# A change to a kernel

A Trainium2 kernel in raw Bass. Each change is traced through the code before it is run; then its result is given, and at the end why.

## The kernel

This version passes the check below. Parts that the changes do not touch are left out, as marked.

~~~python
import math
from contextlib import ExitStack
import numpy as np
import concourse.bass as bass
from concourse import mybir
F32 = mybir.dt.float32
F16 = mybir.dt.float16
BF16 = mybir.dt.bfloat16
U8 = mybir.dt.uint8
ALU = mybir.AluOpType
ACT = mybir.ActivationFunctionType
AX = mybir.AxisListType
P = 128
B, S, D = 8, 256, 512
TT = S // P
KD = D // P
E = 2048
KE = E // P
NTILES = B * TT
PAIRS = B // 2
HC, HW = 32, 8
CH = 1024
LN_SCALE = 2048.0
NORM = 32768.0
LN_EPS = 1e-5
NEG = -1e30
class Chain:
    def __init__(self, eng, sem):
        self.eng, self.sem, self.total, self.at = eng, sem, 0, None
    def step(self, ins):
        self.total += 1
        ins.then_inc(self.sem, 1)
        return ins
    def settle(self):
        value = self.total if self.at is None else self.at + (self.total - self.start)
        self.eng.wait_ge(self.sem, value)
    def link(self, ins):
        self.step(ins)
        self.settle()
    def enter(self, i, per, trips, first=0):
        self.start, self.per, self.trips = self.total, per, trips
        self.at = i * per + (self.start - first * per)
    def leave(self):
        assert self.total - self.start == self.per, (self.total - self.start, self.per)
        self.total = self.start + self.per * self.trips
        self.at = None
def build(nc, t):
    ctx = ExitStack()
    with ctx:
        def sb(name, shape, dt=F32):
            return ctx.enter_context(nc.sbuf_tensor(name, shape, dt))
        def sem(name):
            return ctx.enter_context(nc.semaphore(name))
        X = sb("x_stream", [P, NTILES, D])
        area_a = sb("area_a", [P, 12288])
        area_b = sb("area_b", [P, 12288])
        area_c = sb("area_c", [P, 8192])
        area_g = sb("area_g", [P, 5120])
        xn = sb("xn", [P, 2, TT, D])
        xTh = sb("xT_high", [P, 2, KD, S], F16)
        xTl = sb("xT_low", [P, 2, KD, S], F16)
        stage = sb("stage", [P, 2, CH])
        ident = sb("ident", [P, P])
        identb = sb("ident_bf", [P, P], BF16)
        ones = sb("ones", [P, P])
        stats = sb("stats", [P, TT, 6])
        mv = sb("mean_var", [P, TT, 2])
        rstd = sb("rstd", [P, TT])
        half_pow = sb("half_pow", [P, 16])
        eps_col = sb("eps_col", [P, TT])
# ... lines 71 to 76 stand in the diff
            v = area[:, byte // 4:(byte + n + 3) // 4]
            if dt != F32:
                v = v.bitcast(dt)
            if len(shape) == 2:
                v = v.rearrange("p (a b) -> p a b", a=shape[0])
            if len(shape) == 3:
                v = v.rearrange("p (a b c) -> p a b c", a=shape[0], b=shape[1])
            return v
        names = {}
        def S1(name):
            k = names.setdefault(name, len(names))
            return sc[:, k:k + 1]
        sems = {}
        def sig(name):
            if name not in sems:
                sems[name] = sem(name)
            return sems[name]
        def at(i, par, per, k):
            if i is None:
                return k
            return i * (2 * per) + (par * per + k)
        block = ctx.enter_context(nc.Block())
        vT = view(area_b, 0, [KD * B, S]).rearrange("p (k b) s -> p k b s", k=KD)
        cT = view(area_c, 0, [KD * B, S]).rearrange("p (k b) s -> p k b s", k=KD)
        kv = view(area_b, 32768, [2, KD, 512])
        ctx_nat = view(area_g, 0, [2, TT, D])
        toep = view(area_g, 8192, [2, 512])
        skip_prod = view(area_g, 12288, [TT, D])
        conv_tmp = view(area_g, 16384, [2, 512])
        skip_mat = view(area_a, 0, [TT, P])
        block_mask = view(area_a, 1024, [P])
        skip_col = view(area_a, 1536, [TT])
        def fcount(i, par, sub, n, k):
            if i is None:
                return (8 * sub + par) * n + k
            return i * (2 * n) + ((8 * sub + par) * n + k)
        def front_norm(dve, chain, i, par, sub, xi, buf):
            for t_ in range(TT):
                chain.step(nc.vector.bn_stats(stats[:, t_, :], X[:, xi * TT + t_, :]))
            chain.settle()
            dve.sem_inc(sig("stats_seen"), 1)
            for t_ in range(TT):
                nc.vector.bn_aggr(mv[:, t_, :], stats[:, t_, :]).then_inc(sig("front_stats"), 1)
            dve.wait_ge(sig("front_rstd"), fcount(i, par, sub, 1, 1))
            for t_ in range(TT):
                nc.vector.tensor_scalar(xn[:, buf, t_, :], X[:, xi * TT + t_, :], mv[:, t_, 0:1], rstd[:, t_:t_ + 1],
                                        ALU.subtract, ALU.mult).then_inc(sig("xn_ready"), 1)
        def front_rstd(pool, pchain, i, par, sub):
            pool.wait_ge(sig("front_stats"), fcount(i, par, sub, TT, TT))
            pchain.link(nc.gpsimd.tensor_tensor(rstd[:, :], mv[:, :, 1], eps_col[:, :], ALU.add))
            nc.gpsimd.tensor_tensor(rstd[:, :], rstd[:, :], half_pow[:, 0:TT], ALU.pow).then_inc(sig("front_rstd"), 1)
        def front_transpose(pe, i, par, sub, buf):
            for t_ in range(TT):
                pe.wait_ge(sig("xn_ready"), fcount(i, par, sub, TT, t_ + 1))
                pe.wait_ge(sig("front_bank_free"), fcount(i, par, sub, TT, t_ + 1))
                for k in range(KD):
                    last = nc.tensor.transpose(psum[:, 0, k * P:(k + 1) * P], xn[:, buf, t_, k * P:(k + 1) * P], ident[:, :])
                last.then_inc(sig("xT_ready"), 1)
        def front_high(act, i, par, sub, buf):
            for t_ in range(TT):
                act.wait_ge(sig("xT_ready"), fcount(i, par, sub, TT, t_ + 1))
                nc.scalar.activation(xTh[:, buf, :, t_ * P:(t_ + 1) * P], psum[:, 0, :].rearrange("p (k n) -> p k n", k=KD),
                                     ACT.Copy, scale=LN_SCALE).then_inc(sig("xT_high_ready"), 1)
        def front_low(dve, i, par, sub, buf):
            for t_ in range(TT):
                dve.wait_ge(sig("xT_high_ready"), fcount(i, par, sub - 1, TT, t_ + 1))
                nc.vector.scalar_tensor_tensor(out=xTl[:, buf, :, t_ * P:(t_ + 1) * P],
                                               in0=psum[:, 0, :].rearrange("p (k n) -> p k n", k=KD), scalar=LN_SCALE,
                                               in1=xTh[:, buf, :, t_ * P:(t_ + 1) * P], op0=ALU.mult,
                                               op1=ALU.subtract).then_inc(sig("front_bank_free"), 1)
        def front_done(pe, i, par, sub):
            pe.wait_ge(sig("front_bank_free"), fcount(i, par, sub, TT, TT + 1))
        def following(i, par):
            return i * 2 + 1 if par == 0 else ((i + 1) & 3) * 2
        plan = []
        PREP_NO = {1: 1, 3: 2, 5: 3, 6: 4}
        NORM_NO = {3: 1, 6: 2}
        def add_prep(sub, mats):
            steps = []
            m0 = len(names)
            for k, m in enumerate(mats):
                if m[2] != "sign":
                    for c in range(m[1]):
                        steps.append((len(plan) + len(steps), 1, k, c))
            n1 = len(steps)
            for k, m in enumerate(mats):
                for c in range(m[1]):
# ... lines 164 to 180 stand in the diff
                if pas == 2 and kind == "split" and not scaled:
                    act.wait_ge(sig("prep_scalars"), NORM_NO[sub])
                    scaled = True
                act.wait_ge(sig(f"stage_loaded{j % 2}"), 16 * (j // 2 + 1))
                if pas == 1:
                    nc.scalar.activation(stage[:, j % 2, :], stage[:, j % 2, :], ACT.Abs if kind == "ternary" else ACT.Square,
                                         accum_out=part[:, col:col + 1]).then_inc(sig("stage_free"), 1)
                    col += 1
                elif kind == "split":
                    nc.scalar.activation(mats[k][3][:, c * CH:(c + 1) * CH], stage[:, j % 2, :], ACT.Copy,
                                         scale=S1(f"s_{mats[k][0]}")).then_inc(sig("prep_high"), 1)
                else:
                    nc.scalar.activation(mats[k][3][:, c * CH:(c + 1) * CH], stage[:, j % 2, :], ACT.Sign).then_inc(sig("stage_free"), 1)
        def prep_dve(dve, chain, prep, sub, hi_count):
            mats, steps, n1 = prep
            if n1:
                dve.wait_ge(sig("stage_free"), steps[0][0] + n1)
                col = 0
                nm = 0
                for m in mats:
                    if m[2] != "sign":
                        chain.step(nc.vector.reduce_sum(sc[:, 80 + nm:81 + nm], part[:, col:col + m[1]], AX.X))
                        col += m[1]
                        nm += 1
                chain.settle()
                nc.vector.tensor_copy(part[:, 24:24 + nm], sc[:, 80:80 + nm]).then_inc(sig("prep_sums"), 1)
                dve.wait_ge(sig("prep_total"), PREP_NO[sub])
                chain.link(nc.vector.tensor_scalar(sc[:, 80:80 + nm], psum[:, 7, 0:nm], 1e-30, None, ALU.max))
                if mats[0][2] == "ternary":
                    for k, m in enumerate(mats):
                        n = P * CH * m[1]
                        chain.step(nc.vector.tensor_scalar(S1(f"mean_{m[0]}"), psum[:, 7, k:k + 1], 1.0 / n, None, ALU.mult))
                        chain.step(nc.vector.tensor_scalar(S1(f"up_{m[0]}"), psum[:, 7, k:k + 1], 0.5 / n, 0.5e-8, ALU.mult, ALU.add))
                        chain.step(nc.vector.tensor_scalar(S1(f"dn_{m[0]}"), psum[:, 7, k:k + 1], -0.5 / n, -0.5e-8, ALU.mult, ALU.add))
                    chain.settle()
                else:
                    nc.vector.tensor_copy(sc[:, 88:88 + nm], sc[:, 80:80 + nm]).then_inc(sig("prep_squares"), 1)
                    dve.wait_ge(sig("prep_roots"), NORM_NO[sub])
                    for k, m in enumerate(mats):
                        chain.step(nc.vector.tensor_scalar(S1(f"s_{m[0]}"), sc[:, 88 + k:89 + k], NORM, None, ALU.mult))
                        chain.step(nc.vector.scalar_tensor_tensor(out=S1(f"inv_{m[0]}"), in0=sc[:, 88 + k:89 + k], scalar=1.0 / NORM,
                                                                  in1=sc[:, 80 + k:81 + k], op0=ALU.mult, op1=ALU.mult))
                    chain.settle()
                    nc.vector.tensor_copy(part[:, 24:25], part[:, 24:25]).then_inc(sig("prep_scalars"), 1)
            for j, pas, k, c in steps:
                if pas == 1 or mats[k][2] == "sign":
                    continue
                m = mats[k]
                if m[2] == "ternary":
                    dve.wait_ge(sig(f"stage_loaded{j % 2}"), 16 * (j // 2 + 1))
                    chain.link(nc.vector.tensor_scalar(prep_tmp[:, j % 2, :], stage[:, j % 2, :], S1(f"dn_{m[0]}"), None, ALU.is_lt))
                    nc.vector.scalar_tensor_tensor(out=m[3][:, c * CH:(c + 1) * CH], in0=stage[:, j % 2, :],
                                                   scalar=S1(f"up_{m[0]}"), in1=prep_tmp[:, j % 2, :], op0=ALU.is_gt,
                                                   op1=ALU.subtract).then_inc(sig("stage_free"), 1)
                else:
                    hi_count[0] += 1
                    dve.wait_ge(sig("prep_high"), hi_count[0])
                    nc.vector.scalar_tensor_tensor(out=m[4][:, c * CH:(c + 1) * CH], in0=stage[:, j % 2, :],
                                                   scalar=S1(f"s_{m[0]}"), in1=m[3][:, c * CH:(c + 1) * CH], op0=ALU.mult,
                                                   op1=ALU.subtract).then_inc(sig("stage_free"), 1)
        def prep_pe(pe, sub, nm):
            pe.wait_ge(sig("prep_sums"), PREP_NO[sub])
            nc.tensor.matmul(psum[:, 7, 0:nm], ones[:, :], part[:, 24:24 + nm], start=True, stop=True).then_inc(sig("prep_total"), 1)
        def prep_pool(pool, sub, nm):
            pool.wait_ge(sig("prep_squares"), NORM_NO[sub])
            nc.gpsimd.tensor_tensor(sc[:, 88:88 + nm], sc[:, 88:88 + nm], half_pow[:, 0:nm], ALU.pow).then_inc(sig("prep_roots"), 1)
        prep_tmp = view(area_g, 16384, [2, CH], F16)
        def flat(area, byte, n):
            return view(area, byte, [n], F16)
        prep1 = add_prep(1, [("w0_up", 8, "ternary", flat(area_a, 0, 8192), None),
# ... lines 251 to 267 left out
        def sp_stage0(sp):
            xd = t["x"].rearrange("(n p) d -> p n d", p=P)
            for c in range(4):
                sp.dma_start(X[:, c * 4:(c + 1) * 4, :], xd[:, c * 4:(c + 1) * 4, :]).then_inc(sig("x_loaded"), 16)
# ... lines 272 to 305 left out
        def dve_stage0(dve, dc):
# ... lines 307 to 314 left out
            with dve.Fori(0, PAIRS) as i:
                dc.enter(i, 8, PAIRS)
                for par in range(2):
# ... lines 318 to 322 left out
                    for t_ in range(TT):
                        dve.wait_ge(sig("skip_ps_ready"), at(i, par, TT, t_ + 1 + TT))
                        dc.link(nc.vector.tensor_tensor(conv_tmp[:, t_, :], psum[:, 2 + t_, :], ctx_nat[:, par, t_, :], ALU.mult))
                        xt = X[:, (i * 2 + par) * TT + t_, :]
# ... lines 327 to 330 left out
            with dve.Fori(0, HC // 2) as i:
                dc.enter(i, 6, HC // 2)
                for par in range(2):
                    for m in range(KD):
                        cols = bass.ds((i * 2 + par) * HW, HW)
                        tmp = conv_tmp[:, m % 2, :]
                        dve.wait_ge(sig("y_ready"), at(i, par, KD, m + 1))
                        nc.vector.tensor_tensor(
                            tmp.rearrange("p (b i j) -> p b i j", b=B, i=HW),
                            psum[:, 4 * par + m, :].rearrange("p (b i j) -> p b i j", b=B, i=HW),
                            cT[:, m, :, cols].unsqueeze(3).broadcast_to([P, B, HW, HW]), ALU.mult).then_inc(sig("y_drained"), 1)
                        dve.wait_ge(sig("y_drained"), at(i, par, KD, m + 1 + 2 * KD))
                        r = nc.vector.reduce_sum(vT[:, m, :, cols], tmp.rearrange("p (b i j) -> p b j i", b=B, i=HW), AX.X)
                        if m == KD - 1:
                            r.then_inc(sig("conv_reduced"), 1)
                        else:
                            dc.step(r)
                dc.leave()
            for n in range(NTILES):
                dve.wait_ge(sig("conv_T"), n + 1)
                nc.vector.scalar_tensor_tensor(out=X[:, n, :], in0=psum[:, 2 + n % 4, :], scalar=gates[:, 0:1], in1=X[:, n, :],
                                               op0=ALU.mult, op1=ALU.add).then_inc(sig("conv_added"), 1)
            dve.wait_ge(sig("conv_added"), NTILES)
        def pe_stage0(pe):
            pe.wait_ge(sig("tables_ready"), 1)
            with pe.Fori(0, PAIRS) as i:
                for par in range(2):
                    front_transpose(pe, i, par, 0, par)
                    for t_ in range(TT):
                        pe.wait_ge(sig("skip_prod_ready"), at(i, par, TT, t_ + 1))
                        pe.wait_ge(sig("skip_added"), at(i, par, TT, t_ + 1 + TT))
                        nc.tensor.matmul(psum[:, 2 + t_, :], skip_mat[:, t_, :], skip_prod[:, t_, :], start=True,
                                         stop=True).then_inc(sig("skip_ps_ready"), 1)
            pe.wait_ge(sig("skip_added"), 2 * TT + TT * B)
            with pe.Fori(0, HC // 2) as i:
                for par in range(2):
                    pe.wait_ge(sig(f"toep_loaded{par}"), i * 16 + 16)
                    for m in range(KD):
                        pe.wait_ge(sig("kv_ready"), at(i, par, KD, m + 1))
                        pe.wait_ge(sig("y_drained"), at(i, par, KD, m + 1))
                        for k in range(m + 1):
                            last = nc.tensor.matmul(psum[:, 4 * par + m, :], toep[:, par, (m - k) * P:(m - k + 1) * P],
                                                    kv[:, par, k, :], start=(k == 0), stop=(k == m))
                        last.then_inc(sig("y_ready"), 1)
                    pe.wait_ge(sig("y_ready"), at(i, par, KD, KD))
                    pe.sem_inc(sig("kv_used"), 1)
            pe.wait_ge(sig("conv_reduced"), HC)
            for n in range(NTILES):
                if n >= 4:
                    pe.wait_ge(sig("conv_added"), n - 3)
                for k in range(KD):
                    last = nc.tensor.transpose(psum[:, 2 + n % 4, k * P:(k + 1) * P],
                                               vT[:, k, n // TT, (n % TT) * P:(n % TT + 1) * P], ident[:, :])
                last.then_inc(sig("conv_T"), 1)
        def act_stage0(act):
# ... lines 386 to 397 stand in the diff
            front_rstd(pool, pc, None, 0, 1)
            with pool.Fori(0, PAIRS) as i:
                pc.enter(i, 2, PAIRS)
                for par in range(2):
                    front_rstd(pool, pc, i, par + 1, 1)
                pc.leave()
        def pe_stage1(pe):
            prep_pe(pe, 1, 3)
            pe.wait_ge(sig("weights_ready"), 1)
            front_transpose(pe, None, 0, 1, 0)
            def down(i, par, j):
                for t_ in range(TT):
                    if j == 0:
                        pe.wait_ge(sig("ffn0_added"), at(i, par, TT, t_ + 1))
                    if t_ == 0:
                        pe.wait_ge(sig("hid_low_ready"), at(i, par, NJ, j + 1))
                    for k in (2 * j, 2 * j + 1):
                        for n, h in enumerate((hTh, hTl)):
                            last = nc.tensor.matmul(psum[:, 6 + t_, :], h[:, k, t_ * P:(t_ + 1) * P], w0_down[:, k, :],
                                                    start=(k == 0 and n == 0), stop=(k == KE - 1 and n == 1))
                    if j == NJ - 1:
                        last.then_inc(sig("down_ready"), 1)
            with pe.Fori(0, PAIRS) as i:
                for par in range(2):
                    front_done(pe, i, par, 1)
                    for j in range(NJ):
                        pe.wait_ge(sig("hid_ready"), at(i, par, NJ, j + 1))
                        for side, w in ((0, w0_up), (1, w0_gate)):
                            bank = 2 + 2 * (j % 2) + side
                            for m in (2 * j, 2 * j + 1):
                                out = psum[:, bank, (m % 2) * S:(m % 2 + 1) * S]
                                for k in range(KD):
                                    for n, xt in enumerate((xTh, xTl)):
                                        last = nc.tensor.matmul(out, w[:, k, m * P:(m + 1) * P], xt[:, par, k, :],
                                                                start=(k == 0 and n == 0), stop=(k == KD - 1 and n == 1))
                            last.then_inc(sig("up_gate_ready"), 1)
                        if j >= 2:
                            down(i, par, j - 2)
                        if j == 4:
                            front_transpose(pe, i, par + 1, 1, 1 - par)
# ... lines 438 to 444 stand in the diff
                for par in range(2):
                    for j in range(NJ):
                        act.wait_ge(sig("up_gate_ready"), at(i, par, 2 * NJ, 2 * j + 1))
                        nc.scalar.activation(th[:, j % 2, :], psum[:, 2 + 2 * (j % 2), :], ACT.Tanh,
                                             scale=S1("half_up")).then_inc(sig("tanh_ready"), 1)
                        if j == 4:
                            front_high(act, i, par + 1, 1, 1 - par)
                        act.wait_ge(sig("hid_ready"), at(i, par, NJ, j + 3))
                        nc.scalar.activation(hTh[:, 2 * j:2 * j + 2, :], hid[:, j % 2, :].rearrange("p (m s) -> p m s", m=2),
                                             ACT.Copy, scale=2.0 ** -26).then_inc(sig("hid_high_ready"), 1)
        def dve_stage1(dve, dc):
            prep_dve(dve, dc, prep1, 1, None)
            dc.step(nc.vector.tensor_scalar(S1("half_up"), S1("mean_w0_up"), 1e-8, 0.5 / LN_SCALE, ALU.add, ALU.mult))
            dc.link(nc.vector.tensor_scalar(S1("ffn0"), S1("mean_w0_up"), 1e-8, 8.0, ALU.add, ALU.mult))
            dc.step(nc.vector.tensor_scalar(part[:, 30:31], S1("mean_w0_gate"), 1e-8, S1("ffn0"), ALU.add, ALU.mult))
            dc.settle()
            dc.link(nc.vector.tensor_scalar(part[:, 31:32], S1("mean_w0_down"), 1e-8, part[:, 30:31], ALU.add, ALU.mult))
            dc.link(nc.vector.tensor_tensor(S1("ffn0"), part[:, 31:32], gates[:, 4:5], ALU.mult))
            dve.wait_ge(sig("stage_free"), len(prep1[1]))
            nc.vector.tensor_copy(part[:, 30:31], S1("ffn0")).then_inc(sig("weights_ready"), 1)
            front_norm(dve, dc, None, 0, 1, 0, 0)
            front_low(dve, None, 0, 1, 0)
            with dve.Fori(0, PAIRS) as i:
                dc.enter(i, 20, PAIRS)
                for par in range(2):
                    front_norm(dve, dc, i, par + 1, 1, following(i, par), 1 - par)
                    for j in range(NJ):
                        dve.wait_ge(sig("tanh_ready"), at(i, par, NJ, j + 1))
                        dve.wait_ge(sig("up_gate_ready"), at(i, par, 2 * NJ, 2 * j + 2))
                        dc.link(nc.vector.scalar_tensor_tensor(out=act_a[:, j % 2, :], in0=th[:, j % 2, :], scalar=1.0,
                                                               in1=psum[:, 2 + 2 * (j % 2), :], op0=ALU.add, op1=ALU.mult))
                        nc.vector.tensor_tensor(hid[:, j % 2, :], act_a[:, j % 2, :], psum[:, 3 + 2 * (j % 2), :],
                                                ALU.mult).then_inc(sig("hid_ready"), 1)
                        if j == 4:
                            front_low(dve, i, par + 1, 1, 1 - par)
                        dve.wait_ge(sig("hid_high_ready"), at(i, par, NJ, j + 1))
                        nc.vector.scalar_tensor_tensor(out=hTl[:, 2 * j:2 * j + 2, :],
                                                       in0=hid[:, j % 2, :].rearrange("p (m s) -> p m s", m=2),
                                                       scalar=2.0 ** -26, in1=hTh[:, 2 * j:2 * j + 2, :], op0=ALU.mult,
                                                       op1=ALU.subtract).then_inc(sig("hid_low_ready"), 1)
                    for t_ in range(TT):
                        xt = X[:, (i * 2 + par) * TT + t_, :]
                        dve.wait_ge(sig("down_ready"), at(i, par, TT, t_ + 1))
                        nc.vector.scalar_tensor_tensor(out=xt, in0=psum[:, 6 + t_, :], scalar=S1("ffn0"), in1=xt,
                                                       op0=ALU.mult, op1=ALU.add).then_inc(sig("ffn0_added"), 1)
                dc.leave()
        wkv_w = S1("w_0"); [S1(f"w_{k}") for k in range(1, KD)]
        wkv_u = S1("u_0"); [S1(f"u_{k}") for k in range(1, KD)]
# ... lines 493 to 549 left out
        def dve_stage2(dve, dc):
# ... lines 551 to 555 left out
            with dve.Fori(0, PAIRS) as i:
                dc.enter(i, 38, PAIRS)
                for par in range(2):
# ... lines 559 to 585 left out
                    dc.link(nc.vector.tensor_tensor(wk_no, wk_d[:, 0], wk_p[:, :, 0:S], ALU.mult))
                    dc.link(nc.vector.tensor_tensor(wk_t3, wk_t3, wk_d[:, 1], ALU.add))
                    dc.step(nc.vector.reciprocal(wk_t3, wk_t3))
                    dve.wait_ge(sig("wkv_ev_ready"), at(i, par, 1, 1))
                    dc.link(nc.vector.tensor_tensor(wk_no, wk_no, wk_t2, ALU.add))
                    nc.vector.tensor_tensor(wk_y, wk_no, wk_t3, ALU.mult).then_inc(sig("wkv_y_ready"), 1)
                    for t_ in range(TT):
                        xt = X[:, (i * 2 + par) * TT + t_, :]
# ... lines 594 to 625 left out
                sp.dma_start(raw34[:, offs34[name]:offs34[name] + n], t[name]).then_inc(sig("raw34_loaded"), 16)
            sp.dma_start(view(area_c, 20480, [2048]), t["w2_o"]).then_inc(sig("raw34_loaded"), 16)
            sp.dma_start(mask_u8[64:P], t["mask_q"]).then_inc(sig("mask4_loaded"), 16)
            sp.sem_inc(sig("ffn1_added"), TT)
        def pool_stage3(pool, pc):
            pool.wait_ge(sig("mask4_loaded"), 16)
            for s in range(4):
                for c in range(2):
                    nc.gpsimd.tensor_scalar(KM4[64:P, s, c], mask_u8[64:P, 2 * (s % 2) + c, :].unsqueeze(1).broadcast_to([64, G2, S]),
                                            -BIG, None, ALU.mult).then_inc(sig("mask4_built"), 1)
            pool.wait_ge(sig("mask4_built"), 8)
            prep_pool(pool, 3, 4)
            with pool.Fori(0, PAIRS) as i:
                pc.enter(i, 2, PAIRS)
                for par in range(2):
                    front_rstd(pool, pc, i, par + 1, 3)
                pc.leave()
        def act_stage3(act):
            act.wait_ge(sig("raw34_scaled"), 1)
            for m, (name, n) in enumerate(PARTS34):
                o = offs34[name]
                nc.scalar.activation(square_junk[:, 0:n], raw34[:, o:o + n], ACT.Square,
                                     accum_out=part[:, m:m + 1]).then_inc(sig("square34_ready"), 1)
                act.wait_ge(sig("square34_ready"), m + 1)
            act.wait_ge(sig("prep_scalars"), NORM_NO[3])
            for name, n in PARTS34:
                o = offs34[name]
                nc.scalar.activation(w34h[:, o:o + n], raw34[:, o:o + n], ACT.Copy, scale=S1(f"s_{name}")).then_inc(sig("high34_ready"), 1)
            with act.Fori(0, PAIRS) as i:
                for par in range(2):
                    front_high(act, i, par + 1, 3, 1 - par)
        def norms(dve, dc, sub, mats, source, col):
            nm = len(mats)
            nc.vector.tensor_copy(part[:, 24:24 + nm], source).then_inc(sig("prep_sums"), 1)
            dve.wait_ge(sig("prep_total"), PREP_NO[sub])
            dc.link(nc.vector.tensor_scalar(sc[:, 80:80 + nm], psum[:, 7, 0:nm], 1e-30, None, ALU.max))
            nc.vector.tensor_copy(sc[:, 88:88 + nm], sc[:, 80:80 + nm]).then_inc(sig("prep_squares"), 1)
            dve.wait_ge(sig("prep_roots"), NORM_NO[sub])
            for k, m in enumerate(mats):
                dc.step(nc.vector.tensor_scalar(S1(f"s_{m}"), sc[:, 88 + k:89 + k], NORM, None, ALU.mult))
                dc.step(nc.vector.scalar_tensor_tensor(out=S1(f"inv_{m}"), in0=sc[:, 88 + k:89 + k], scalar=1.0 / NORM,
                                                       in1=sc[:, 80 + k:81 + k], op0=ALU.mult, op1=ALU.mult))
            dc.settle()
        def dve_stage3(dve, dc):
            dve.wait_ge(sig("raw34_loaded"), 16 * 6)
            w = raw34[:, 0:KD * D].rearrange("p (k n) -> p k n", k=KD)
            dc.step(nc.vector.tensor_tensor(w, w, w1_scale.unsqueeze(1).broadcast_to([P, KD, D]), ALU.mult))
            dc.settle()
# ... lines 674 to 680 stand in the diff
            for m, (name, n) in enumerate(PARTS34):
                o = offs34[name]
                dve.wait_ge(sig("high34_ready"), m + 1)
                nc.vector.scalar_tensor_tensor(out=w34l[:, o:o + n], in0=raw34[:, o:o + n], scalar=S1(f"s_{name}"),
                                               in1=w34h[:, o:o + n], op0=ALU.mult, op1=ALU.subtract).then_inc(sig("low34_ready"), 1)
            dve.wait_ge(sig("low34_ready"), 3)
            with dve.Fori(0, PAIRS) as i:
                dc.enter(i, 8, PAIRS)
                for par in range(2):
                    front_norm(dve, dc, i, par + 1, 3, following(i, par), 1 - par)
                    front_low(dve, i, par + 1, 3, 1 - par)
                    for t_ in range(TT):
                        xt = X[:, (i * 2 + par) * TT + t_, :]
                        dve.wait_ge(sig("ffn1_ready"), at(i, par, TT, t_ + 1))
                        nc.vector.scalar_tensor_tensor(out=xt, in0=psum[:, 2 + t_, :], scalar=S1("ffn1"), in1=xt,
                                                       op0=ALU.mult, op1=ALU.add).then_inc(sig("ffn1_added"), 1)
                    for t_ in range(TT):
                        xt = X[:, (i * 2 + par) * TT + t_, :]
                        dve.wait_ge(sig("ffn1_added"), at(i, par, TT, t_ + 1 + TT))
                        dc.step(nc.vector.tensor_tensor(xt, xt, ffn1_bias, ALU.add))
                dc.leave()
            dc.settle()
        def product3(out, a, b, first, last_):
            combos = ((a[0], b[0]), (a[0], b[1]), (a[1], b[0]))
            for n, (u, v) in enumerate(combos):
                r = nc.tensor.matmul(out, u, v, start=(first and n == 0), stop=(last_ and n == 2))
            return r
        def pe_stage3(pe):
            prep_pe(pe, 3, 4)
            pe.wait_ge(sig("low34_ready"), 3)
            wh, wl = w34("w1", D)
            with pe.Fori(0, PAIRS) as i:
                for par in range(2):
                    front_done(pe, i, par, 3)
                    for t_ in range(TT):
                        pe.wait_ge(sig("ffn1_added"), at(i, par, TT, t_ + 1))
                        rows = slice(t_ * P, (t_ + 1) * P)
                        for k in range(KD):
                            last = product3(psum[:, 2 + t_, :], (xTh[:, par, k, rows], xTl[:, par, k, rows]),
                                            (wh[:, k, :], wl[:, k, :]), k == 0, k == KD - 1)
                        last.then_inc(sig("ffn1_ready"), 1)
                    front_transpose(pe, i, par + 1, 3, 1 - par)
        H2, G2, HD2 = 32, 8, 16
        ST = 4 * HD2
        BIG = 60000.0
        QS, KS, MS = 2.0 ** 7, 2.0 ** 14, 2.0 ** -6
        HALF = H2 // 2
        SLOT_MAX, SLOT_PAD = 3 * HD2, 3 * HD2 + 1
# ... lines 729 to 753 left out
        pT4 += [stage[:, n, :].rearrange("p (k n) -> p k n", k=TT) for n in range(2)]
# ... lines 755 to 807 left out
        def pool_stage4(pool, pc):
# ... lines 809 to 811 left out
            def bias(i, st):
                pool.wait_ge(sig("x4_added"), nth(i, st, 1, 1))
                xt = X[:, i * 4 + st, :]
# ... lines 815 to 1026 left out
        def act_stage4(act):
# ... lines 1028 to 1074 left out
            for n, (b_, w) in enumerate(((b2_q, D), (b2_kv, 2 * P))):
                nc.scalar.activation(square_junk4[:, 0:w], b_, ACT.Square, accum_out=part[:, 8 + n:9 + n]).then_inc(sig("bound_sums_ready"), 1)
# ... lines 1077 to 1138 left out
        def dve_stage4(dve, dc):
# ... lines 1140 to 1176 left out
            def x_stats(i, par, xi):
                for t_ in range(TT):
                    dc.step(nc.vector.bn_stats(stats[:, t_, :], X[:, xi * TT + t_, :]))
# ... lines 1180 to 1183 left out
            def x_scale(i, par, xi):
                dve.wait_ge(sig("front_rstd"), fcount(i, par, 4, 1, 1))
                for t_ in range(TT):
                    nc.vector.tensor_scalar(xn[:, par % 2, t_, :], X[:, xi * TT + t_, :], mv[:, t_, 0:1], rstd[:, t_:t_ + 1],
# ... lines 1188 to 1194 left out
            def maxima(i, st, u):
                dve.wait_ge(sig("s4_ready"), nth(i, st, G2, u + 1))
                src = psum[:, 2:4, :].rearrange("p a (h k) -> p (a h) k", h=2)
                nc.vector.tensor_reduce(max4[:, st % 2, 4 * u:4 * u + 4], src, AX.X, ALU.max, negate=True).then_inc(sig("max4_ready"), 1)
            def o_norm(i, st, hf):
# ... lines 1200 to 1202 left out
                dc.link(nc.vector.reciprocal(rsum4, src[:, :, :, HD2]))
                nc.vector.tensor_tensor(o_nat[:, hf * 256:(hf + 1) * 256].rearrange("p (g h d) -> p h g d", g=4, h=4), src[:, :, :, 0:HD2],
                                        rsum4.unsqueeze(3).broadcast_to([P, 4, 4, HD2]), ALU.mult).then_inc(sig("o4_nat_ready"), 1)
            def x_add(i, st):
                xt = X[:, i * 4 + st, :]
# ... lines 1208 to 1233 left out
            dc.link(nc.vector.tensor_scalar(part[:, 14:16], part[:, 14:16], 1.0, None, ALU.max))
            dc.step(nc.vector.scalar_tensor_tensor(out=S1("exp4"), in0=part[:, 14:15], scalar=HD2 ** -0.5 / (QS * KS), in1=part[:, 15:16],
                                                   op0=ALU.mult, op1=ALU.mult))
            dc.link(nc.vector.reciprocal(part[:, 12:14], part[:, 14:16]))
# ... lines 1238 to 1342 left out
        def sp_stage5(sp):
# ... lines 1344 to 1346 left out
            prep_load(sp, prep5)
            sp.sem_inc(sig("z5_ready"), 4)
            sp.sem_inc(sig("y5_drained"), 1)
        def pool_stage5(pool, pc):
            pool.wait_ge(sig("bound_squares_ready"), 2)
            nc.gpsimd.tensor_tensor(part[:, 29:30], part[:, 28:29], half_pow[:, 0:1], ALU.pow).then_inc(sig("bound_roots_ready"), 1)
            with pool.Fori(0, PAIRS) as i:
                pc.enter(i, 6, PAIRS)
                for par in range(2):
                    front_rstd(pool, pc, i, par + 1, 5)
                    for t_ in range(TT):
                        pool.wait_ge(sig("stats5_ready"), at(i, par, TT, t_ + 1))
                        pc.link(nc.gpsimd.tensor_tensor(rstd5, mv5[:, 1:2], eps_col[:, 0:1], ALU.add))
# ... lines 1360 to 1364 left out
        def pe_stage5(pe):
            prep_pe(pe, 5, 2)
            pe.wait_ge(sig("weights_ready"), 2)
            with pe.Fori(0, PAIRS) as i:
                for par in range(2):
                    front_done(pe, i, par, 5)
                    for t_ in range(TT):
                        for n in range(4):
                            if n == 0 or t_ == 1:
                                pe.wait_ge(sig("z5_ready") if t_ else sig("h5_low_ready5"), at(i, par, 4 * TT, 4 + n + 1) if t_ else at(i, par, 4 * TT, 1))
                            for k in range(KD):
                                for m, xt in enumerate((xTh, xTl)):
# ... lines 1377 to 1390 left out
                    for t_ in range(TT):
                        pe.wait_ge(sig("y5_drained"), at(i, par, TT, t_ + 1))
                        for n in range(4):
                            pe.wait_ge(sig("h5_low_ready5"), at(i, par, 4 * TT, 4 * t_ + n + 2))
                            for k in range(4 * n, 4 * n + 4):
                                for m, h in enumerate((h5h[t_], h5l[t_])):
# ... lines 1397 to 1399 left out
        def act_stage5(act):
            act.wait_ge(sig("tables_loaded"), 128)
            act.wait_ge(sig("weights5_tables"), 1)
            nc.scalar.activation(z5[:, 0, :], b5_syn, ACT.Square, accum_out=part[:, 27:28]).then_inc(sig("bound_sums_ready"), 1)
            prep_act(act, prep5, 5, None)
            with act.Fori(0, PAIRS) as i:
                for par in range(2):
                    for k in range(HALVINGS):
                        act.wait_ge(sig("cand5_ready"), at(i, par, HALVINGS, k + 1))
                        nc.scalar.activation(junk5[:, 1, :], z5[:, 1, :], ACT.Sign, bias=cand5[:, 1:2], scale=-1.0,
                                             accum_out=count5[:, 1:2]).then_inc(sig("count5_ready"), 1)
# ... lines 1411 to 1416 left out
        def dve_stage5(dve, dc):
# ... lines 1418 to 1432 left out
            dc.link(nc.vector.scalar_tensor_tensor(out=part[:, 31:32], in0=S1("mean_w2_syn"), scalar=float(D), in1=part[:, 30:31],
                                                   op0=ALU.mult, op1=ALU.add))
            dc.link(nc.vector.tensor_scalar(part[:, 31:32], part[:, 31:32], 1.0 / NORM, 1e-30, ALU.mult, ALU.max))
# ... lines 1436 to 1438 left out
            dve.wait_ge(sig("stage_free"), len(plan5))
            nc.vector.tensor_copy(part[:, 30:31], S1("k5")).then_inc(sig("weights_ready"), 1)
            nc.vector.tensor_copy(part[:, 29:30], S1("k5")).then_inc(sig("h5_low_ready5"), 1)
            with dve.Fori(0, PAIRS) as i:
                dc.enter(i, 294, PAIRS)
                for par in range(2):
# ... lines 1445 to 1452 left out
                    dc.link(nc.vector.reduce_max(max5, z5, AX.X))
# ... lines 1454 to 1458 left out
                    for k in range(HALVINGS):
                        dve.wait_ge(sig("cand5_ready"), at(i, par, HALVINGS, k + 1))
                        dc.step(nc.vector.tensor_scalar(junk5[:, 0, :], z5[:, 0, :], cand5[:, 0:1], 0.0, ALU.is_ge, ALU.add,
                                                        accum_out=count5[:, 0:1]))
# ... lines 1463 to 1489 left out
                    for t_ in range(TT):
# ... lines 1491 to 1494 left out
                        dc.link(nc.vector.tensor_tensor(y5, y5, b5_out, ALU.add))
                        dc.link(nc.vector.bn_stats(stats5, y5))
# ... lines 1497 to 1499 left out
                        dc.link(nc.vector.tensor_scalar(y5, y5, mv5[:, 0:1], rstd5, ALU.subtract, ALU.mult))
                        dc.link(nc.vector.tensor_tensor(y5, y5, gamma5, ALU.mult))
                        dc.link(nc.vector.tensor_tensor(y5, y5, beta5, ALU.add))
                        xt = X[:, (i * 2 + par) * TT + t_, :]
                        dc.link(nc.vector.tensor_tensor(xt, xt, y5, ALU.add))
# ... lines 1505 to 1525 left out
        cb6 = stage[:, 0, :].rearrange("p (k s) -> p k s", k=KD)
        ch6 = stage[:, 1, 0:512].bitcast(F16).rearrange("p (k s) -> p k s", k=KD)
        cl6 = stage[:, 1, 512:1024].bitcast(F16).rearrange("p (k s) -> p k s", k=KD)
        small6 = sb("small6", [P, 96])
# ... lines 1530 to 1532 left out
        key_w6 = sb("key_w6", [P, P])
        norm_w6 = view(area_b, 16384, [2, P])
        tri6 = sb("tri6", [P, P], BF16)
# ... lines 1536 to 1538 left out
        def sp_stage6(sp):
            sp.wait_ge(sig("stage_done"), 2)
            prep_load(sp, prep6)
# ... lines 1542 to 1660 left out
        def act_stage6(act):
            prep_act(act, prep6, 6, None)
            act.wait_ge(sig("weights_ready"), 3)
            with act.Fori(0, PAIRS) as i:
                for par in range(2):
# ... lines 1666 to 1684 left out
                    for t_ in range(TT):
# ... lines 1686 to 1695 left out
                        for h in range(H3):
# ... lines 1697 to 1701 left out
                            nc.scalar.activation(p6[:, h % 2, 0:nk], psum[:, 2 + h % 2, 0:nk], ACT.Exp, bias=nmax6[:, h % 2:h % 2 + 1],
                                                 scale=-1.0, accum_out=sum6[:, h:h + 1]).then_inc(sig("p6_ready"), 1)
# ... lines 1704 to 1707 left out
        def dve_stage6(dve, dc):
# ... lines 1709 to 1723 left out
            dve.wait_ge(sig("stage_free"), prep6[1][-1][0] + 1)
            dc.settle()
            nc.vector.tensor_copy(part[:, 30:31], S1("q6")).then_inc(sig("weights_ready"), 1)
            def rotate(i, par, r, n, wq, t_, extra):
                m = n + extra
                dve.wait_ge(sig("n6_ready"), at(i, par, NR6, r + 1))
                dc.link(nc.vector.reduce_sum(squares6[:, 0:m], r6[:, 0:m, :], AX.X))
# ... lines 1731 to 1737 left out
                dc.link(nc.vector.tensor_tensor(r6[:, 0:n, :], r6[:, 0:n, :], turn6[:, 0:n, :], ALU.add))
# ... lines 1739 to 1741 left out
            with dve.Fori(0, PAIRS) as i:
                dc.enter(i, PER6, PAIRS)
                for par in range(2):
# ... lines 1745 to 1751 left out
                    for t_ in range(TT):
                        rotate(i, par, TT + t_, H3, 0, t_, 0)
                        nk = NK6[t_]
                        for h in range(H3 + 1):
                            if h < H3:
                                u = t_ * H3 + h
                                dve.wait_ge(sig("s6_ready"), at(i, par, TT * H3, u + 1))
                                nc.vector.tensor_reduce(nmax6[:, h % 2:h % 2 + 1], psum[:, 2 + h % 2, 0:nk], AX.X,
                                                        ALU.min).then_inc(sig("nmax6_ready"), 1)
                            if h >= 1:
# ... lines 1762 to 1765 left out
                                if v % 4 == 3:
                                    q = v // 4
                                    dve.wait_ge(sig("p6_ready"), at(i, par, TT * H3, u + 1))
                                    dc.link(nc.vector.reciprocal(rsum6[:, 4 * q:4 * q + 4], sum6[:, 4 * q:4 * q + 4]))
# ... lines 1770 to 1773 left out
                        xt = X[:, (i * 2 + par) * TT + t_, :]
# ... lines 1775 to 1792 left out
        def sp_stage7(sp):
# ... lines 1794 to 1797 left out
            prep_load(sp, prep7)
            sp.sem_inc(sig("hid7_ready"), 2 * 2)
            sp.sem_inc(sig("y7_drained"), TT)
            with sp.Fori(0, PAIRS) as i:
                for par in range(2):
                    sp.wait_ge(sig("x7_ready"), at(i, par, TT, TT))
                    xo = t["out"].rearrange("(b t p) d -> p b t d", p=P, t=TT)
                    sp.dma_start(xo[:, i * 2 + par], X[:, bass.ds((i * 2 + par) * TT, TT), :]).then_inc(sig("stored"), 16)
# ... lines 1806 to 1814 left out
        def pe_stage7(pe):
# ... lines 1816 to 1818 left out
            def down(i, par, j):
                for t_ in range(TT):
# ... lines 1821 to 1824 left out
                    for k in (2 * j, 2 * j + 1):
                        for n, h in enumerate((hTh7, hTl7)):
# ... lines 1827 to 1830 left out
            with pe.Fori(0, PAIRS) as i:
                for par in range(2):
                    front_done(pe, i, par, 7)
                    for j in range(NJ):
                        pe.wait_ge(sig("hid7_ready"), at(i, par, 2 * NJ, 2 * j + 2))
                        for m in (2 * j, 2 * j + 1):
                            out = psum[:, 2 + j % 2, (m % 2) * S:(m % 2 + 1) * S]
                            for k in range(KD):
                                for n, xt in enumerate((xTh, xTl)):
# ... lines 1840 to 1848 left out
        def act_stage7(act):
            act.wait_ge(sig("tables_loaded"), 272)
            nc.scalar.activation(part[:, 0:KE], up_scale, ACT.Square, accum_out=part[:, 24:25]).then_inc(sig("bound_sums_ready"), 1)
            prep_act(act, prep7, 7, None)
# ... lines 1853 to 1867 left out
        def dve_stage7(dve, dc):
# ... lines 1869 to 1876 left out
            dc.link(nc.vector.tensor_tensor(part[:, 30:31], part[:, 30:31], gates[:, 7:8], ALU.mult))
            dc.link(nc.vector.tensor_tensor(S1("y7"), part[:, 30:31], out_scale, ALU.mult))
            dc.link(nc.vector.tensor_scalar(down_scale, down_scale, S1("y7"), None, ALU.mult))
            dve.wait_ge(sig("stage_free"), prep7[1][-1][0] + 1)
            nc.vector.tensor_copy(part[:, 30:31], S1("y7")).then_inc(sig("weights_ready"), 1)
            with dve.Fori(0, PAIRS) as i:
                dc.enter(i, 4, PAIRS)
                for par in range(2):
# ... lines 1885 to 1895 left out
                    for t_ in range(TT):
                        xt = X[:, (i * 2 + par) * TT + t_, :]
# ... lines 1898 to 1910 left out
        def _(pool):
            pc = Chain(pool, sig("pool_steps"))
            pc.link(nc.gpsimd.memset(half_pow[:, :], -0.5))
            pc.link(nc.gpsimd.memset(eps_col[:, :], LN_EPS))
# ... lines 1915 to 1985 left out
~~~

## The check

Each version is built for the chip and then run in the instruction-level simulator with its race detector on. The run must end, and the outputs must be finite and agree with the reference within bounds. A version can fail by a data race, a semaphore race, a deadlock, NaN or inf, wrong values, a read of memory that it has not written, or a refusal by the build. The simulator fills memory that was never written with NaN and refuses most reads of bytes that still belong to an earlier tile.

## Change 1, to the kernel above

~~~diff
--- before.py
+++ after.py
@@ -71,6 +71,7 @@
         gates = sb("gates", [P, 8])
         sc = sb("scalars", [P, 96])
         part = sb("partial_sums", [P, 32])
+        ctx_sums = sb("ctx_sums", [P, KD])
         psum = ctx.enter_context(nc.psum_tensor("psum", [P, 8, 512], F32))
         def view(area, byte, shape, dt=F32):
             n = int(np.prod(shape)) * (4 if dt == F32 else 1 if dt == U8 else 2)
@@ -164,17 +165,30 @@
                     steps.append((len(plan) + len(steps), 2, k, c))
             plan.extend(steps)
             return mats, steps, n1
-        def prep_load(sp, prep):
+        def prep_load(sp, prep, first=0):
             mats, steps, n1 = prep
-            for j, pas, k, c in steps:
+            for j, pas, k, c in steps[first:]:
                 if j >= 2:
                     sp.wait_ge(sig("stage_free"), j - 1)
                 sp.dma_start(stage[:, j % 2, :], t[mats[k][0]][:, c * CH:(c + 1) * CH]).then_inc(sig(f"stage_loaded{j % 2}"), 16)
-        def prep_act(act, prep, sub, hi_count):
+        def prep_sums(act, prep):
+            mats, steps, n1 = prep
+            def load(j, k, c):
+                if j >= 2:
+                    act.wait_ge(sig("stage_free"), j - 1)
+                act.dma_start(stage[:, j % 2, :], t[mats[k][0]][:, c * CH:(c + 1) * CH]).then_inc(sig(f"stage_loaded{j % 2}"), 16)
+            for col, (j, pas, k, c) in enumerate(steps[:n1]):
+                if col == 0:
+                    load(j, k, c)
+                if col + 1 < n1:
+                    load(*steps[col + 1][:1], *steps[col + 1][2:])
+                act.wait_ge(sig(f"stage_loaded{j % 2}"), 16 * (j // 2 + 1))
+                nc.scalar.activation(stage[:, j % 2, :], stage[:, j % 2, :], ACT.Abs, accum_out=part[:, col:col + 1]).then_inc(sig("stage_free"), 1)
+        def prep_act(act, prep, sub, hi_count, first=0):
             mats, steps, n1 = prep
             col = 0
             scaled = False
-            for j, pas, k, c in steps:
+            for j, pas, k, c in steps[first:]:
                 kind = mats[k][2]
                 if pas == 2 and kind == "ternary":
                     continue
@@ -386,12 +400,13 @@
             act.wait_ge(sig("constants_loaded"), 64)
             nc.scalar.activation(gates[:, :], gates[:, :], ACT.Tanh).then_inc(sig("gates_ready"), 1)
             act.wait_ge(sig("ctxT_loaded"), 16 * KD)
+            prep_sums(act, prep1)
             for k in range(KD):
                 nc.scalar.activation(view(area_a, 8192 + 8192 * k, [2048]), cT[:, k].rearrange("p b s -> p (b s)"), ACT.Square,
-                                     accum_out=part[:, 16 + k:17 + k]).then_inc(sig("ctx_squares_ready"), 1)
+                                     accum_out=ctx_sums[:, k:k + 1]).then_inc(sig("ctx_squares_ready"), 1)
         NJ = KE // 2
         def sp_stage1(sp):
-            prep_load(sp, prep1)
+            prep_load(sp, prep1, prep1[2])
             sp.sem_inc(sig("hid_ready"), 2)
             sp.sem_inc(sig("ffn0_added"), TT)
         def pool_stage1(pool, pc):
@@ -438,7 +453,7 @@
                     down(i, par, NJ - 2)
                     down(i, par, NJ - 1)
         def act_stage1(act):
-            prep_act(act, prep1, 1, None)
+            prep_act(act, prep1, 1, None, prep1[2])
             front_high(act, None, 0, 1, 0)
             act.wait_ge(sig("weights_ready"), 1)
             with act.Fori(0, PAIRS) as i:
@@ -674,7 +689,7 @@
             nc.vector.tensor_scalar(ffn1_bias, ffn1_bias, gates[:, 5:6], None, ALU.mult).then_inc(sig("raw34_scaled"), 1)
             dve.wait_ge(sig("square34_ready"), 3)
             dve.wait_ge(sig("ctx_squares_ready"), KD)
-            dc.link(nc.vector.reduce_sum(part[:, 3:4], part[:, 16:16 + KD], AX.X))
+            dc.link(nc.vector.reduce_sum(part[:, 3:4], ctx_sums[:, :], AX.X))
             norms(dve, dc, 3, [m for m, _ in PARTS34] + ["ctx"], part[:, 0:4], 0)
             nc.vector.scalar_tensor_tensor(out=S1("ffn1"), in0=S1("inv_w1"), scalar=1.0 / LN_SCALE, in1=gates[:, 5:6],
                                            op0=ALU.mult, op1=ALU.mult).then_inc(sig("prep_scalars"), 1)
~~~

### Trace

1. Hunks in order.
   - (a) A new SBUF tensor `ctx_sums` [P, KD] = [128, 4] fp32, 16 bytes per partition.
   - (b) `prep_load` takes `first` and skips that many steps. A new `prep_sums(act, prep)` issues the pass-1 loads from the ACT queue into `stage[:, j % 2, :]`, signals `stage_loaded0/1`, and runs Abs into `part[:, col]` with `stage_free`. `prep_act` takes `first`.
   - (c) `act_stage0` calls `prep_sums(act, prep1)` before the context squares. The squares accumulate into `ctx_sums` and still write junk into `area_a`.
   - (d) `sp_stage1` loads from `prep1[2]` on.
   - (e) `act_stage1` runs `prep_act` from `prep1[2]`.
   - (f) `dve_stage3` reduces `ctx_sums` instead of `part[:, 16:20]`.

2. Size of the plan. `add_prep` appends pass-1 steps for every matrix that is not "sign", then pass-2 steps. `prep1` begins with `("w0_up", 8, "ternary", flat(area_a, 0, 8192), None)`, and `prep_pe(pe, 1, 3)` shows three matrices. With D·E/128 = 8192 values per partition and CH = 1024, each has 8 chunks. So n1 = 24 and pass 1 is j = 0..23. Columns 0..23 of `part` are written and the totals start at 24, so `part` has room.

3. Does `prep_sums` deadlock on its own queue? At col 0, loads j=0 and j=1 go out without a wait; ACT then waits `stage_loaded0` >= 16 and runs Abs, so `stage_free` = 1. At col 1, load j=2 waits `stage_free` >= 1, which Abs 0 meets, then ACT waits `stage_loaded1` >= 16. At col 12, load j=13 waits >= 12, met by Abs 0..11, and ACT then waits `stage_loaded0` >= 16*7 = 112. At col 23 there is no further load; the wait is `stage_loaded1` >= 16*12 = 192. Each wait is met by an earlier instruction. The call `load(*steps[col + 1][:1], *steps[col + 1][2:])` passes j, k and c, which matches its signature.

4. Can a load overwrite a slot still in use? Load j+1 reuses the slot of j-1, and its wait `stage_free` >= j covers Abs 0..j-1 by their completion increments. The in-place Abs has finished by then. This closes.

5. Do the two issuing queues make a semaphore race? SP's first load is now j=24 and waits `stage_free` >= 23, so Abs 22 has completed, and ACT had already waited for `stage_loaded0` = 192 before it. Load 24 then takes it to 208, the value DVE asks for with `16 * (j // 2 + 1)`. Load 25 waits `stage_free` >= 24, after Abs 23 saw `stage_loaded1` = 192. The Trainium skill warns that two DMAs in flight on one semaphore can fill each other's count; here the earlier one is always consumed before the later is issued. No such race.

6. New operands. An ACT-issued DMA is plain HWDGE, which the skill's DMA page permits. `ctx_sums[:, k:k + 1]` is an SBUF accumulator target. `ctx_sums` is written for k = 0..3 before `ctx_squares_ready` reaches 4, and `dve.wait_ge(sig("ctx_squares_ready"), KD)` precedes the reduction. No unwritten read.

7. Do the values change? Previously Abs of columns 16..19 overwrote the context sums in `part`. The new name separates them and gives the true sum of squares. `s_ctx` is NORM over the root, so a scaled element is at most 32768 in magnitude, within fp16. The new source of the norm gives no fault.

8. `act_stage1` with `first = 24`: every remaining step of the three weights is ternary pass 2 if all are of that kind, as the three `mean_w0_*` scalars indicate, and `if pas == 2 and kind == "ternary": continue` skips it. So ACT's next work after stage 0 is `front_high(act, None, 0, 1, 0)`.

9. The order of squares and sums on ACT has been reversed. Before the change, ACT ran the four squares in stage 0, then the 24 Abs in stage 1. DVE's `dve.wait_ge(sig("stage_free"), steps[0][0] + n1)` therefore came after the squares: ACT is strict FIFO by the skill and the Abs increments follow them. Now Abs 0..23 come first, so `stage_free` = 24 is reached with no square yet executed.

10. Which bytes depend on that? Square k writes `view(area_a, 8192 + 8192 * k, [2048])`: bytes 8192..16383 for k=0, and up to 40959 for k=3. DVE's pass 2 writes `m[3][:, c * CH:(c + 1) * CH]`; for `w0_up` that is `flat(area_a, 0, 8192)`, fp16, bytes 0..16383. Chunk c covers 2048c..2048c+2047, so chunks 4..7 cover 8192..16383, exactly the junk of square 0.

11. Is there another edge from the squares to that DVE write? The squares signal only `ctx_squares_ready`, and the printed wait on it is in `dve_stage3`. In `prep_dve`, DVE waits for `stage_free` 24, `prep_total` from PE, and `stage_loaded` from SP. PE's `prep_pe` waits for `prep_sums` from DVE. SP's load 24 waits on `stage_free` 23, and later loads on `stage_free` from the Abs and DVE's own pass 2. None of these follows the squares.

12. Could a later ACT signal cover it? `front_high` waits `xT_ready` from `front_transpose(pe, None, 0, 1, 0)`, which PE reaches after `weights_ready`. DVE increments that only after `dve.wait_ge(sig("stage_free"), len(prep1[1]))`, that is, after all pass-2 writes. So ACT's next signal comes too late.

13. Does DVE's stage 0 work order it? Its printed waits are on `skip_ps_ready`, `y_ready`, `y_drained`, `conv_T` and `conv_added`, from PE and DVE. The printed act_stage0 has no convolution work after the squares. The long convolution probably leaves ACT time to finish, but elapsed time is not an ordering. Lines 307 to 314 and the end of the file are left out; an extra wait there is not shown.

14. Effect if the race lands badly: squares would overwrite ternary weights. In the likely timing the values survive, yet a detector that goes by semaphores sees two unordered writes to `area_a`.

15. Weighing: the staging protocol, counts, new buffer and value change all close. The remaining fault is the lost ordering between ACT's square junk in `area_a` and DVE's writes of ternary `w0_up` chunks 4..7 (and the following matrices if they lie there). It is unordered on every schedule by the printed lines. The forecast is a data race on SBUF.

Verdict before the run: it fails with a data race (chance of passing: 14 in 100).

### Result

The version failed with a data race.

~~~text
RaceCondition: Single-core race (core 0)
WRITE(area_a) without proper synchronization with prior op WRITE(area_a) which is Activation instruction #50, but this WRITE is only synchronized with Activation instructions through #49.
Prior Instruction I-1262 : ACT Activation out=[dt.float32@area_a_set+2048:[[12288, 128], [1, 2048]], dt.float32@ctx_sums_set:[[4, 128], [1, 1]]] in=[dt.float32@area_c_set:[[8192, 128], [1, 2048]], 0, 1, 0] func=ActivationFunctionType.Square  update:S[ctx_squares_ready]++1
Current Instruction I-3766 : DVE TensorScalarPtr wait:S[dve_steps]>=149 out=[dt.float16@area_a_set+4096:[[24576, 128], [1, 1024]]] in=[dt.float32@stage_set:[[2048, 128], [1, 1024]], dt.float32@scalars_set+26:[[96, 128], [1, 1]], dt.float16@area_g_set+8192:[[10240, 128], [1, 1024]]] op0=AluOpType.is_gt reverse0=False op1=AluOpType.subtract reverse1=False apply_transpose=False is_tensor_scalar_addr=False is_scalar_tensor_tensor=True is_tensor_tensor_scan=False negate_second_output=False  update:S[stage_free]++1
~~~

## Trying a fix

Steps 9 to 12 found this fault. I-1262, Activation #50, is square 0 (`area_a` offset 2048, byte 8192); I-3766 is DVE's `w0_up` chunk 4 (fp16 offset 4096, same byte). The sums through #49 are covered. Squares must precede the sums; swapping them needs no new semaphore.

~~~diff
--- before.py
+++ after.py
@@ -401,8 +401,8 @@
             nc.scalar.activation(gates[:, :], gates[:, :], ACT.Tanh).then_inc(sig("gates_ready"), 1)
             act.wait_ge(sig("ctxT_loaded"), 16 * KD)
-            prep_sums(act, prep1)
             for k in range(KD):
                 nc.scalar.activation(view(area_a, 8192 + 8192 * k, [2048]), cT[:, k].rearrange("p b s -> p (b s)"), ACT.Square,
                                      accum_out=ctx_sums[:, k:k + 1]).then_inc(sig("ctx_squares_ready"), 1)
+            prep_sums(act, prep1)
         NJ = KE // 2
         def sp_stage1(sp):
~~~

With the squares first, the 24th `stage_free` increment follows all four on ACT, so DVE's existing wait covers every junk write, whichever matrix lies there. The sums stay in stage 0 with ACT's own loads; no count or allocation changes. The remaining risk is a use of `stage` or `part` in left-out stage 0 lines, or a fault that the race hid, such as the corrected context norm. Passing is likely. Chance of passing: 90 in 100.

The patched version passed the check.

The run confirms that the restored order closes the race and that no second fault shows in the simulator; the patched version was not run on a chip. It cures the fault. "Squares must precede the sums" is too strong: a DVE wait on `ctx_squares_ready` before the ternary writes would also order them. What is given up is starting the sums before the squares; they stay in stage 0 on ACT's queue.

## Why change 1 failed

DVE is ordered only through the ACT instruction whose increment it waits for, by the message and the code; before the change the wait on the Abs count covered the squares too. The Trainium skill's overview calls unsynchronised access to one memory a real hazard. Damage on a chip was not tested: DVE writes after an exchange with PE and further loads, so it looks unlikely but is not excluded.

The trace in hindsight. Steps 9 to 11 decided it and hold: the squares moved behind the Abs, the byte overlap, and no other edge to DVE.

Steps 2 and 8 inferred the sizes and kinds of the other two matrices, whose lines are left out. Step 13 rested on left-out lines and on "probably leaves ACT time", and step 14 on "likely timing". The message settles step 13's doubt about an extra wait, but not whether values would have been damaged. The patched version's pass agrees with steps 3 to 7 on the two-queue staging and the new sums, in the simulator only.

To carry over. When work is moved earlier on one engine, list what it now overtakes: a consumer's wait on the moved work's semaphore may have silently ordered those instructions' reads and writes too. Compare their bytes with what the consumer reads or writes after that wait, and where they overlap and at least one side writes (in PSUM, where they share a bank and quadrant, reads included), look for another edge that orders the two.
